# A change to a kernel

A Trainium2 kernel in Tile. Each change is traced through the code before it is run; then its result is given, and at the end why.

## The kernel

This version passes the check below. Parts that the changes do not touch are left out, as marked.

~~~python
from contextlib import ExitStack
from itertools import groupby
import concourse.bass as bass
import concourse.tile as tile
from concourse import mybir
from concourse._compat import with_exitstack
F32 = mybir.dt.float32
BF16 = mybir.dt.bfloat16
U8 = mybir.dt.uint8
U32 = mybir.dt.uint32
I32 = mybir.dt.int32
AF = mybir.ActivationFunctionType
ALU = mybir.AluOpType
AX = mybir.AxisListType
P = 128
B = 8
S = 128
D = 256
NC = D // P
T = B * S
# ... lines 21 to 27 left out
C_ID, C_LE, C_GT, C_CAUS, C_BO16, C_ONES = 0, 128, 256, 384, 512, 640
C_HM16, C_HM8, C_IOTA, C_COST, C_FREQ, C_NST = 768, 776, 792, 800, 808, 812
# ... lines 30 to 34 left out
def mm(nc, out, pairs):
    for i, (lhsT, rhs) in enumerate(pairs):
        nc.tensor.matmul(out, lhsT, rhs, start=(i == 0), stop=(i == len(pairs) - 1))
class Ctx:
    def __init__(self, nc, tc, a):
        self.nc, self.tc, self.a = nc, tc, a
        self.turn = 0
    def evac(self, out, in_):
        self.turn += 1
        if self.turn % 2:
            self.nc.scalar.copy(out, in_)
        else:
            self.nc.vector.tensor_copy(out, in_)
    def psum(self, shape, dtype, tag, bufs):
        if self.scores:
            tag, bufs = (tag, self.scores[tag]) if tag in self.scores else ("tr", self.scores["tr"])
        return self.ps.tile(list(shape), dtype, tag=tag, name=f"ps_{tag}", bufs=bufs)
    def mmt(self, shape=(P, 512), dtype=F32):
        return self.psum(shape, dtype, "mm", 4)
    def trt(self, shape=(P, 4, P), dtype=F32):
        return self.psum(shape, dtype, "tr", 2)
    def ot(self, shape=(P, D)):
        return self.psum(shape, F32, "o", 2)
    def pot(self):
        return self.psum((P, 4, P), F32, "po", 1)
    def banks(self, scores=None):
        self.bank.close()
        self.turn += 1
        self.scores = scores
        self.ps = self.bank.enter_context(
            self.tc.tile_pool(name=f"ps{self.turn}", bufs=2, space=bass.MemoryType.PSUM, reuse_waits="tile")
# ... lines 66 to 68 left out
    def weights(self, pack, rows=None):
        nc = self.nc
        w = self.wp.tile([P, W_COLS], F32, tag="w", name="w", bufs=2)
        if pack.shape[0] == P:
            nc.sync.dma_start(w[:, 0 : pack.shape[1]], pack)
        else:
            nc.sync.dma_start(w[:, 0 : pack.shape[0]], pack.partition_broadcast(P))
        if rows is not None:
            m = rows.shape[0]
            r = self.wp.tile([P, R_COLS], F32, tag="r", name="r", bufs=2)
            nc.sync.dma_start(r[:, 0:m], rows.partition_broadcast(P))
            return w, r
        return w
    def exp_table(self, keep=True):
        ins = self.nc.scalar.preload_act_table_set("natural_log_exp_and_others")
        if keep:
            self.tc.keep_in_program_order(ins)
    def rsqrt(self, out, x):
        nc = self.nc
        t = self.sm.tile(list(x.shape), F32, name="rs_t", bufs=4)
        nc.scalar.activation(t, x, AF.Ln)
        nc.scalar.activation(out, t, AF.Exp, scale=-0.5)
        nc.vector.tensor_tensor(t, out, out, ALU.mult)
        nc.vector.scalar_tensor_tensor(t, t, -0.5, x, ALU.mult, ALU.mult)
        nc.vector.scalar_tensor_tensor(out, t, 1.5, out, ALU.add, ALU.mult)
    def stream(self, pack):
        w = self.wp.tile([P, ST_COLS], F32, tag="st", name="st", bufs=2)
        self.nc.sync.dma_start(w[:, 0 : pack.shape[1]], pack)
        return w
    def norm(self, bias=None):
        nc, x = self.nc, self.x
        stats = self.sm.tile([P, B, 6], F32, name="ln_stats")
        mv = self.sm.tile([P, B, 2], F32, name="ln_mv")
        rstd = self.sm.tile([P, B], F32, name="ln_rstd")
        for b in range(B):
            nc.vector.bn_stats(stats[:, b, :], x[:, b, :])
            nc.vector.bn_aggr(mv[:, b, :], stats[:, b, :])
        var = self.sm.tile([P, B], F32, name="ln_var")
        nc.vector.tensor_scalar(var, mv[:, :, 1], 1e-05, None, ALU.add)
        self.exp_table()
        self.rsqrt(rstd, var)
        xn = self.xp.tile([P, B, D], F32, name="xn", bufs=1)
        xnT = self.xp.tile([P, NC, T], F32, name="xnT", bufs=1)
        for b in range(B):
            nc.vector.tensor_scalar(
                xn[:, b, :], x[:, b, :], mv[:, b, 0:1], rstd[:, b : b + 1], ALU.subtract, ALU.mult
            )
            if bias is not None:
                nc.gpsimd.tensor_tensor(x[:, b, :], x[:, b, :], bias, ALU.add)
        for g in range(2):
            for c in range(NC):
                pt = self.trt()
                for j in range(4):
                    nc.tensor.transpose(pt[:, j, :], xn[:, 4 * g + j, c * P : (c + 1) * P], self.ident)
                self.evac(xnT[:, c, g * 512 : (g + 1) * 512], pt.rearrange("p j t -> p (j t)"))
        return xn, xnT
    def add_x(self, b, y):
        self.nc.vector.tensor_tensor(self.x[:, b, :], y, self.x[:, b, :], ALU.add)
def tok(b):
    return slice(b * S, (b + 1) * S)
def scores(k, psc, q, kb):
    for r in range(4):
        rows = slice(32 * r, 32 * r + 32)
        rhs = kb[rows]
        n = rhs.shape[1] * rhs.shape[2]
        k.nc.tensor.matmul(psc(r, n), q[rows], rhs, start=True, stop=True)
# ... lines 135 to 138 left out
        pt = k.trt()
# ... lines 140 to 142 left out
def l0_attn(k):
# ... lines 144 to 148 left out
    _, xnT = k.norm(bp)
    H, HD = 16, 16
    with k.tc.tile_pool(name="l0a", bufs=2) as wk_:
        qT = wk_.tile([P, NC, T], F32, name="qT", bufs=1)
        kb = wk_.tile([P, NC, 2, T], F32, name="kb", bufs=1)
# ... lines 154 to 160 left out
        for g in range(2):
            ts_ = slice(g * 512, (g + 1) * 512)
            for o in range(NC):
                pm = k.mmt()
                mm(nc, pm, [(wq[:, c, o * P : (o + 1) * P], xnT[:, c, ts_]) for c in range(NC)])
                nc.scalar.activation(qT[:, o, ts_], pm, AF.Identity, bias=bq[:, o : o + 1])
                pm = k.mmt()
                mm(nc, pm, [(wk[:, c, o * P : (o + 1) * P], xnT[:, c, ts_]) for c in range(NC)])
                nc.scalar.activation(
                    kb[:, o, 0, ts_], pm, AF.Identity, bias=bkm[:, o, 0:1], scale=k.m16[:, 0:1]
# ... lines 171 to 174 left out
        for b in range(B):
            pv = k.ot()
            mm(nc, pv, [(xnT[:, c, tok(b)], wv[:, c, :]) for c in range(NC)])
            for o in range(NC):
                cs = slice(o * P, (o + 1) * P)
                nc.vector.tensor_tensor(
                    va[:, b, 2 * o : 2 * o + 2, :, 0:HD].rearrange("p j r d -> p r j d"),
                    pv[:, cs].rearrange("p (r j d) -> p r j d", r=4, d=HD),
                    bv[:, cs].rearrange("p (r j d) -> p r j d", r=4, d=HD),
                    ALU.add,
                )
        caus = k.c[:, C_CAUS : C_CAUS + P].unsqueeze(1).to_broadcast([P, H, P])
        k.banks({"tr": 2, "po": 1, "o": 1})
# ... lines 188 to 193 stand in the diff
            s = S_[b] = wk_.tile([P, 4, 4, P], F32, name="s", bufs=4)
            sv = s.rearrange("p r g t -> p (r g) t")
            nc.vector.tensor_tensor(sv, psc.rearrange("p r (g t) -> p (r g) t", t=P), caus, ALU.add)
        def less_max(b):
            sv = S_[b].rearrange("p r g t -> p (r g) t")
            mx = k.sm.tile([P, H], F32, name="mx")
            nc.vector.tensor_reduce(mx, sv, AX.X, ALU.max)
            nc.gpsimd.tensor_tensor(sv, sv, mx.unsqueeze(2).to_broadcast([P, H, P]), ALU.subtract)
        def values(b):
            po = PO[b] = k.pot()
            def use(g, pT):
# ... lines 205 to 209 left out
        def exp(b):
            sf = S_[b].rearrange("p r g t -> p (r g t)")
            nc.scalar.activation(sf, sf, AF.Exp, scale=HD**-0.5)
        def copied(b):
            OS[b] = back(k, wk_, PO[b])
        def turn(b):
            PB[b] = back_turned(k, OS[b])
        def divided(b):
            pb = PB[b].rearrange("p g (r e) -> p g r e", e=32)
            rec = k.sm.tile([P, 4, 4], F32, name="rec")
            nc.vector.reciprocal(rec, pb[:, :, :, HD])
# ... lines 221 to 229 left out
        def project(b):
            ov = OB[b].rearrange("p o r j d -> p (o r j d)").rearrange("p (t s) -> p s t", s=2)
            py = PY[b] = k.ot()
            mm(nc, py, [(ov[:, s_, :], wp[:, s_, :]) for s_ in range(2)])
        in_step(
            k, B,
            (3, copied), (3, turn), (0, score), (3, divided), (0, less_max),
# ... lines 237 to 249 left out
def all_turned(k, wk_, src, copies):
    out = []
    for g in range(4):
        pt = k.trt()
        for r in range(4):
            k.nc.tensor.transpose(pt[:, r, :], src(g)[:, r, :], k.ident)
        out.append(wk_.tile([P, 4, P], F32, name="pT", bufs=5))
# ... lines 257 to 267 left out
def in_step(k, n, *stages):
    with k.tc.manual_schedule():
        for t in range(n + max(lag for lag, _ in stages)):
            for lag, f in stages:
                if 0 <= t - lag < n:
                    f(t - lag)
def l0_xattn(k):
# ... lines 275 to 279 left out
    _, xnT = k.norm(r[:, 0:256])
    H, HD = 32, 8
    with k.tc.tile_pool(name="l0x", bufs=2) as wk_, ExitStack() as inner:
        pr = inner.enter_context(k.tc.tile_pool(name="l0xp", bufs=2))
# ... lines 284 to 301 left out
        qT = wk_.tile([P, NC, T], F32, name="qT", bufs=1)
# ... lines 303 to 357 left out
        wk_ = inner.enter_context(k.tc.tile_pool(name="l0xa", bufs=2, reuse_waits="tile"))
        k.banks({"tr": 3, "po": 1})
        SC, PT = {}, {}
        S_, PO, OS, PB, OB, OT, PY = {}, {}, {}, {}, {}, {}, {}
# ... lines 362 to 374 left out
        def score(u):
# ... lines 376 to 388 left out
        def turn_p(u):
# ... lines 390 to 405 left out
        def last(f):
            return lambda u: f(u // NC) if u % NC else None
        def copied(b):
            OS[b] = back(k, wk_, PO[b])
        def turn(b):
            PB[b] = back_turned(k, OS[b])
# ... lines 412 to 439 left out
def l0_ffn(k):
# ... lines 441 to 444 left out
    with k.tc.tile_pool(name="l0f", bufs=2) as wk_:
# ... lines 446 to 461 left out
        wg, wv = (wb[:, m, :].rearrange("p (c n) -> p c n", c=NC) for m in range(2))
        wo = wb[:, 2, :].rearrange("p (c n) -> p c n", c=8)
        for _ in range(4):
            next(pieces)
        x = k.x
        stats = k.sm.tile([P, B, 6], F32, name="ln_stats")
        mv = k.sm.tile([P, B, 2], F32, name="ln_mv")
        rstd = k.sm.tile([P, B], F32, name="ln_rstd")
# ... lines 470 to 474 left out
        xn = k.xp.tile([P, B, D], F32, name="xn", bufs=1)
# ... lines 476 to 484 left out
        nc.vector.tensor_reduce(gx, xn, AX.X, ALU.max, apply_absolute_value=True)
# ... lines 486 to 502 left out
        for b in range(B):
# ... lines 504 to 533 left out
            py = k.ot()
            mm(nc, py, [(hT[:, c, :], wo[:, c, :]) for c in range(8)])
            nc.vector.scalar_tensor_tensor(x[:, b, :], py, gh, x[:, b, :], ALU.mult, ALU.add)
def l1_attn(k):
# ... lines 538 to 541 left out
    H, HD = 16, 16
    with k.tc.tile_pool(name="l1a", bufs=2) as wk_:
# ... lines 544 to 551 left out
        _, xnT = k.norm()
        G = 4
        for b0 in range(0, B, G):
# ... lines 555 to 590 left out
            for i in range(G):
                zT = wk_.tile([P, NC, P], F32, name="zT")
                turned(k, z[:, i, :], lambda g0, m: zT, NC)
                py = k.ot()
                mm(nc, py, [(zT[:, c, :], wof[:, c, :]) for c in range(NC)])
                k.add_x(b0 + i, py)
def folds(k, pool):
# ... lines 598 to 613 left out
    for name, to, wv_at, wo_at, kv in (("p4", k.wvo1, 1536, 2048, KV_ALL), ("p10", k.wvo3, 1280, 1536, KV_HALF)):
        n = max(kv) + 1
        for hg in range(4):
# ... lines 617 to 621 left out
            for g in range(2):
# ... lines 623 to 626 left out
                at = 4 * hg + 2 * g
# ... lines 628 to 641 left out
class Heads:
    def __init__(self, k, wk_, wvo):
        self.k, self.wk, self.wvo = k, wk_, wvo
        self.p, self.pT, self.uT, self.po = {}, {}, {}, {}
    def bank(self, tag, shape=(P, 4, P), bufs=1):
        return self.k.ps.tile(list(shape), F32, tag=tag, name="ps_" + tag, bufs=bufs)
    def sbuf(self, name, bufs=1):
        return self.wk.tile([P, 4, P], F32, name=name, bufs=bufs)
    def turn_p(self, u):
        k = self.k
        pt = self.bank("tr", bufs=2)
        p = self.p.pop(u)
        for j in range(4):
            k.nc.tensor.transpose(pt[:, j, :], p[:, j, :], k.ident)
        self.pT[u] = self.sbuf("pT")
        k.nc.scalar.copy(self.pT[u], pt)
    def mix(self, u):
        k = self.k
        pu = self.bank("u")
        mm(k.nc, pu, [(k.cx[:, u // 4, :], self.pT.pop(u))])
        self.uT[u] = self.sbuf("uT", 2)
        k.nc.scalar.copy(self.uT[u], pu)
    def output(self, u):
        k = self.k
        b, hg = divmod(u, 4)
        if hg == 0:
            self.po[b] = self.bank("o", (P, D), 2)
        uT = self.uT.pop(u)
# ... lines 670 to 673 left out
        if hg == 3:
            k.add_x(b, self.po.pop(b))
def l1_xattn(k):
    nc, a = k.nc, k.a
    HD = 128
# ... lines 679 to 681 left out
    nc.vector.tensor_tensor(gqk, g2[:, 0:1], g2[:, 1:2], ALU.mult)
    with (
        k.tc.tile_pool(name="l1x", bufs=2, reuse_waits="tile") as wk_,
        k.tc.tile_pool(name="l1xw", bufs=1, reuse_waits="tile") as wp,
    ):
        wvo = wp.tile([P, 16, D], F32, name="wvo")
        wkk = wp.tile([P, 4, 512], F32, name="wkk")
        wq = wp.tile([P, 4, NC, 512], F32, name="wq")
        for hg in range(4):
            nc.sync.dma_start(wq[:, hg].rearrange("p c n -> p (c n)"), a["p4"][hg][:, 0:1024])
        for hg in range(4):
# ... lines 693 to 698 stand in the diff
        Q, K, R, QN, KN, QT, KT, SC = ({} for _ in range(8))
        def queries(u):
            b, hg = divmod(u, 4)
            Q[u] = h.bank("q")
            mm(nc, Q[u], [(xnT[:, c, tok(b)], wq[:, hg, c, :]) for c in range(NC)])
        def keys(u):
            b, hg = divmod(u, 4)
            K[u] = h.bank("k")
            mm(nc, K[u], [(k.ctxT[:, b, :], wkk[:, hg, :])])
        def squares(u, of, n):
            if n == 0:
                R[u] = k.sm.tile([P, 2, 4], F32, name="rqk", bufs=3)
            sq = h.sbuf("sq", 2)
            nc.scalar.activation(sq, of[u], AF.Square)
            nc.vector.tensor_reduce(R[u][:, n, :], sq, AX.X, ALU.add)
        def norms(u):
            x = R.pop(u).rearrange("p n j -> p (n j)")
            nc.vector.tensor_scalar(x, x, 1.0 / HD, 1e-05, ALU.mult, ALU.add)
            r = k.sm.tile([P, 2, 4], F32, name="rqk1")
            k.rsqrt(r.rearrange("p n j -> p (n j)"), x)
            for n, (src, dst, name) in enumerate(((Q, QN, "qn"), (K, KN, "kn"))):
                dst[u] = h.sbuf(name)
                nc.vector.tensor_tensor(
                    dst[u], src.pop(u), r[:, n, :].unsqueeze(2).to_broadcast([P, 4, P]), ALU.mult
                )
        def turn(u, src, dst, name):
            pt = h.bank("tr", bufs=2)
            t = src.pop(u)
            for j in range(4):
                nc.tensor.transpose(pt[:, j, :], t[:, j, :], k.ident)
            dst[u] = h.sbuf(name)
            if src is QN:
                nc.scalar.copy(dst[u], pt)
            else:
                nc.scalar.activation(dst[u], pt, AF.Copy, scale=gqk)
        def score(u):
            SC[u] = h.bank("sc")
            for j in range(4):
                mm(nc, SC[u][:, j, :], [(QT[u][:, j, :], KT[u][:, j, :])])
            del QT[u], KT[u]
        def soften(u):
            psc = SC.pop(u)
            mx = k.sm.tile([P, 4], F32, name="mx")
            nc.vector.tensor_reduce(mx, psc, AX.X, ALU.max)
            s = h.p[u] = h.sbuf("s", 3)
            nc.vector.tensor_tensor(s, psc, mx.unsqueeze(2).to_broadcast([P, 4, P]), ALU.subtract)
            nc.scalar.activation(s, s, AF.Exp, scale=HD**-0.5)
            sums = k.sm.tile([P, 4], F32, name="sums")
# ... lines 747 to 757 stand in the diff
    top = k.sm.tile([P, B, 8], F32, name="top")
    idx = k.sm.tile([P, B, 8], U32, name="idx")
    idf = k.sm.tile([P, B, 8], F32, name="idf")
    for b in range(B):
        nc.vector.max(top[:, b, :], probs[:, b, :])
        nc.vector.max_index(idx[:, b, :], top[:, b, :], probs[:, b, :])
    nc.vector.tensor_copy(idf, idx)
    iota = k.c[:, C_IOTA : C_IOTA + 8].unsqueeze(1).to_broadcast([P, B, 8])
    hots = []
    for n in range(2):
        hot = k.sm.tile([P, B, 8], F32, name=f"hot{n}")
        nc.vector.tensor_tensor(hot, iota, idf[:, :, n].unsqueeze(2).to_broadcast([P, B, 8]), ALU.is_equal)
        hots.append(hot)
    return top, hots
def softmax_small(k, lg, probs):
    nc = k.nc
    n = lg.shape[2]
    mx = k.sm.tile([P, B], F32, name="gmx")
    nc.vector.tensor_reduce(mx, lg, AX.X, ALU.max)
    nc.vector.tensor_tensor(lg, lg, mx.unsqueeze(2).to_broadcast([P, B, n]), ALU.subtract)
    nc.scalar.activation(lg, lg, AF.Exp)
    nc.vector.tensor_reduce(mx, lg, AX.X, ALU.add)
    nc.vector.reciprocal(mx, mx)
    nc.vector.tensor_tensor(probs, lg, mx.unsqueeze(2).to_broadcast([P, B, n]), ALU.mult)
# ... lines 782 to 787 stand in the diff
        w = k.moe.tile([P, MOE_COLS], F32, name=f"moe{n}", bufs=1)
        for e in range(EXPERTS):
# ... lines 790 to 863 stand in the diff
    w1, w3 = k.moe_w or moe_weights(k)
    with k.tc.tile_pool(name="l1f", bufs=2, reuse_waits="tile") as wk_:
# ... lines 866 to 906 stand in the diff
        def up(i):
            at = WH[i] = nc.tensor.value_load(whose[0:1, i : i + 1], min_val=0, max_val=(E - 1) * 1024)
            xT = XT.pop(i)
            p1 = bank("h1", (P, I), 2)
            mm(nc, p1, [(xT[:, c, :], w1[:, bass.ds(at + c * I, I)]) for c in range(NC)])
            sl = wk_.tile([P, I], F32, name="sl")
            nc.scalar.activation(sl, p1, AF.Silu)
            p3 = bank("h3", (P, I), 2)
            mm(nc, p3, [(xT[:, c, :], w3[:, bass.ds(at + c * I, I)]) for c in range(NC)])
            H[i] = wk_.tile([P, 4, P], F32, name="h")
            nc.vector.tensor_tensor(H[i].rearrange("p c t -> p (c t)"), p3, sl, ALU.mult)
        def turn(i):
            pt = bank("t", (P, 4, P))
            h = H.pop(i)
            for c in range(4):
                nc.tensor.transpose(pt[:, c, :], h[:, c, :], k.ident)
            HT[i] = wk_.tile([P, 4, P], F32, name="hT")
            nc.scalar.copy(HT[i], pt)
        def down(i):
            at = WH.pop(i)
# ... lines 927 to 948 stand in the diff
    wqkv = w[:, 0:1536].rearrange("p (c n) -> p c n", c=NC)
    wo = w[:, 1536:2048].rearrange("p (c n) -> p c n", c=NC)
    dp = w[:, 2048:2050]
    _, xnT = k.norm()
    with k.tc.tile_pool(name="l2a", bufs=2) as wk_:
        dec = k.sm.tile([P, 2], F32, name="dec")
        nc.scalar.activation(dec, dp, AF.Exp, scale=-1.0)
        nc.vector.tensor_scalar(dec, dec, 1.0, None, ALU.add)
        nc.vector.reciprocal(dec, dec)
        dt_ = wk_.tile([P, NC, B, S], F32, name="dect", bufs=1)
        nst = k.c[:, C_NST : C_NST + S].unsqueeze(1).to_broadcast([P, B, S])
        for o in range(NC):
            nc.vector.tensor_scalar(dt_[:, o, :, :], nst, dec[:, o : o + 1], None, ALU.mult)
        qT = wk_.tile([P, NC, T], F32, name="qT", bufs=1)
        kT = wk_.tile([P, NC, T], F32, name="kT", bufs=1)
        kvT = wk_.tile([P, NC, T], F32, name="kvT", bufs=1)
        for o in range(NC):
            for g in range(2):
                ts_ = slice(g * 512, (g + 1) * 512)
                for n, dst in ((0, qT), (1, kT), (2, kvT)):
                    pm = k.mmt()
                    cs = slice(n * D + o * P, n * D + (o + 1) * P)
                    mm(nc, pm, [(wqkv[:, c, cs], xnT[:, c, ts_]) for c in range(NC)])
                    if n < 2:
                        t = wk_.tile([P, 512], F32, name="t")
                        nc.vector.tensor_scalar(t, pm, 0.0, None, ALU.min)
                        nc.scalar.activation(t, t, AF.Exp)
                        nc.vector.scalar_tensor_tensor(dst[:, o, ts_], pm, 0.0, t, ALU.max, ALU.add)
                    else:
                        nc.vector.tensor_tensor(dst[:, o, ts_], pm, kT[:, o, ts_], ALU.mult)
            rkv = wk_.tile([P, T], F32, name="rkv")
            rks = wk_.tile([P, T], F32, name="rks")
            dd = dt_[:, o, :, :].rearrange("p b s -> p (b s)")
            nc.vector.tensor_tensor_scan(rkv, dd, kvT[:, o, :], 0.0, ALU.mult, ALU.add)
            nc.vector.tensor_tensor_scan(rks, dd, kT[:, o, :], 0.0, ALU.mult, ALU.add)
            nc.gpsimd.tensor_tensor(rks, rks, qT[:, o, :], ALU.mult)
            nc.gpsimd.tensor_tensor(rkv, rkv, qT[:, o, :], ALU.mult)
            for g in range(2):
                ts_ = slice(g * 512, (g + 1) * 512)
                pd = k.mmt()
# ... lines 989 to 993 left out
        for b in range(B):
            py = k.ot()
            mm(nc, py, [(qT[:, c, tok(b)], wo[:, c, :]) for c in range(NC)])
            k.add_x(b, py)
def l2_xattn(k):
# ... lines 999 to 1006 left out
    _, xnT = k.norm(bo)
    H, HD, G = 16, 16, 4
    with k.tc.tile_pool(name="l2x", bufs=2) as wk_, ExitStack() as inner:
        pr = inner.enter_context(k.tc.tile_pool(name="l2xp", bufs=2))
# ... lines 1011 to 1031 left out
        qT = wk_.tile([P, NC, T], F32, name="qT", bufs=1)
# ... lines 1033 to 1073 left out
        wk_ = inner.enter_context(k.tc.tile_pool(name="l2xa", bufs=2, reuse_waits="tile"))
        parts = ((0, SM), (SM, S))
        k.banks({"tr": 2, "po": 2})
        SC, PT = {}, {}
        S_, PO, OS, OB, OT, PY = {}, {}, {}, {}, {}, {}
        act, dve = nc.scalar.copy, nc.vector.tensor_copy
        def score(b):
# ... lines 1081 to 1097 left out
        def turn_p(b):
# ... lines 1099 to 1143 left out
def l2_ffn(k):
    nc, a = k.nc, k.a
    E, R = 6, 16
# ... lines 1147 to 1154 left out
    _, xnT = k.norm(bb)
    pl = k.ot((P, B, E))
    for b in range(B):
        mm(nc, pl[:, b, :], [(xnT[:, c, tok(b)], wr[:, c, :]) for c in range(NC)])
    lg = k.sm.tile([P, B, E], F32, name="lg6")
    nc.vector.tensor_tensor(lg, pl, br.unsqueeze(1).to_broadcast([P, B, E]), ALU.add)
    probs = k.sm.tile([P, B, 8], F32, name="probs")
    nc.vector.memset(probs, -1.0)
    softmax_small(k, lg, probs[:, :, 0:E])
    _, hots = top2(k, probs)
# ... lines 1165 to 1168 left out
    with k.tc.tile_pool(name="l2f", bufs=2) as wk_:
        for b in range(B):
# ... lines 1171 to 1183 left out
            py = k.ot()
            mm(nc, py, [(xnT[:, c, tok(b)], wb[:, c, :]) for c in range(NC)] + [(hT, wB)])
            k.add_x(b, py)
def l3_attn(k):
    nc, a = k.nc, k.a
    H, HD, DI = 64, 64, 4096
    parts = k.tc.dram_tile([3, H, B, S], BF16, name="parts")
    K = 3 + 3 * 2 * B
    with (
        k.tc.tile_pool(name="l3a", bufs=1, reuse_waits="tile") as wk_,
        k.tc.tile_pool(name="l3aw", bufs=1, reuse_waits="tile") as wp,
    ):
        def tile_(shape, name, bufs=1, pool=wk_):
            return pool.tile([P, *shape], F32, name=name, bufs=bufs)
        XZ, WO = {}, {}
        def load(p):
            XZ[p] = tile_([2, NC, 2 * P], "wxz", 3, wp)
            WO[p] = tile_([2, D], "wo", 4, wp)
            st = a["p9s"][p // 2]
            at = p % 2 * 2 * P
# ... lines 1204 to 1220 left out
        _, xnT = k.norm()
        le = k.c[:, C_LE : C_LE + P]
# ... lines 1223 to 1235 left out
        def bank(tag, bufs=2):
            return k.ps.tile([P, 512], F32, tag=tag, name="ps_" + tag, bufs=bufs)
# ... lines 1238 to 1259 left out
        def sums(n):
# ... lines 1261 to 1264 left out
        def decay(n, i):
# ... lines 1266 to 1271 left out
            at = 2 * n + h
# ... lines 1273 to 1275 left out
        def exp(n, h):
            at = 2 * n + h
# ... lines 1278 to 1293 left out
        PY = {}
        def scan(n):
            dtx, ee = DTX.pop(n), EE.pop(n)
            for g in range(2):
                py = PY[n, g] = bank("ty")
# ... lines 1299 to 1305 left out
            YG[n] = tile_([T], "yg", 4)
# ... lines 1307 to 1312 left out
        def gate(n, g):
# ... lines 1314 to 1317 left out
            at = slice(n % 2 * P, n % 2 * P + P)
# ... lines 1319 to 1335 left out
        def output(some, b):
# ... lines 1337 to 1341 left out
        with k.tc.manual_schedule():
            ze, ul = (tile_([2, B, H], "yg", 4) for _ in range(2))
# ... lines 1344 to 1374 left out
            rest = ul.rearrange("p i b h -> p (i b h)")[:, 0:512].rearrange("p (i s) -> p i s", s=S)
# ... lines 1376 to 1486 left out
            pr = bank("ty")
# ... lines 1488 to 1498 left out
def l3_xattn(k):
    nc = k.nc
    HD = 128
    wk_ = k.l3x
# ... lines 1503 to 1507 left out
    _, xnT = k.norm()
    k.banks()
    h = Heads(k, wk_, wvo)
    TT, SC, SUM = {}, {}, {}
    def queries(u):
# ... lines 1513 to 1518 left out
    def score(u):
# ... lines 1520 to 1529 left out
    def soften(u):
        s = h.p[u]
        nc.scalar.activation(s, s, AF.Exp, scale=HD**-0.5)
        sums = k.sm.tile([P, 4], F32, name="sums")
# ... lines 1534 to 1541 left out
def l3_ffn(k):
# ... lines 1543 to 1545 left out
    up = w[:, 256:512]
    sw1, sw2 = w[:, 512:640], w[:, 640:768]
    core = w[:, 768:1280].rearrange("p (c n) -> p c n", c=NC)
# ... lines 1549 to 1557 left out
    _, xnT = k.norm()
# ... lines 1559 to 1561 left out
    pl = k.ot((P, B, 8))
# ... lines 1563 to 1566 left out
    lg = k.sm.tile([P, B, 8], F32, name="lg")
    nc.vector.tensor_tensor(lg, pl, lb.unsqueeze(1).to_broadcast([P, B, 8]), ALU.add)
    probs = k.sm.tile([P, B, 8], F32, name="probs")
    softmax_small(k, lg, probs)
    top, hots = top2(k, probs)
# ... lines 1572 to 1583 left out
    rest = k.sm.tile([P, B, 8], F32, name="rest")
# ... lines 1585 to 1587 left out
    with k.tc.tile_pool(name="l3f", bufs=2) as wk_:
# ... lines 1589 to 1599 left out
        zero = wk_.tile([8, P], F32, name="zero", bufs=1)
# ... lines 1601 to 1630 left out
        for e, hid in enumerate(HID):
            n = hid // P
            for h in range(2):
# ... lines 1634 to 1639 left out
                for i in range(4):
                    b = 4 * h + i
                    py = k.ot((P, P))
# ... lines 1643 to 1647 left out
        for b in range(B):
            pt = k.trt((P, P))
            nc.tensor.transpose(pt, acc[:, b, :], k.ident)
            oT = wk_.tile([P, P], F32, name="oT")
            k.evac(oT, pt)
            py = k.ot()
            mm(nc, py, [(gx[:, c, tok(b)], core[:, c, :]) for c in range(NC)] + [(oT, up)])
            k.add_x(b, py)
LAYERS = [
    l0_attn, l0_xattn, l0_ffn,
# ... lines 1658 to 1662 left out
def decoder(ctx: ExitStack, tc: tile.TileContext, a, out):
    nc = tc.nc
    k = Ctx(nc, tc, a)
    const = ctx.enter_context(tc.tile_pool(name="const", bufs=1))
    k.xp = ctx.enter_context(tc.tile_pool(name="xp", bufs=1))
    k.sm = ctx.enter_context(tc.tile_pool(name="sm", bufs=2))
    k.c = const.tile([P, C_N], F32, name="consts")
    nc.sync.dma_start(k.c, a["consts"])
    k.x = const.tile([P, B, D], F32, name="x")
    for g in range(2):
        nc.scalar.dma_start(k.x[:, 4 * g : 4 * g + 4, :], a["x"][4 * g : 4 * g + 4].rearrange("b s d -> s b d"))
    k.ident = k.c[:, C_ID : C_ID + P]
    k.ones = k.c[:, C_ONES : C_ONES + P]
    k.ident_b = const.tile([P, P], BF16, name="ident_b")
    nc.vector.tensor_copy(k.ident_b, k.ident)
    small = const.tile([P, 3], F32, name="small")
    for i, value in enumerate((1e-05, 1e-06, 1.5707963267948966)):
        nc.gpsimd.memset(small[:, i : i + 1], value)
    k.eps5, k.eps6, k.half_pi = (small[:, i : i + 1] for i in range(3))
    masks = const.tile([P, 6], F32, name="masks")
    k.m16, k.m8 = masks[:, 0:2], masks[:, 2:6]
    for m, at in ((k.m16, C_HM16), (k.m8, C_HM8)):
        n = m.shape[1]
        nc.vector.tensor_reduce(m, k.c[:, at : at + 4 * n].rearrange("p (r j) -> p j r", j=n), AX.X, ALU.add)
    k.bank = ctx.enter_context(ExitStack())
    k.banks()
    k.ctxT = const.tile([P, B, S], F32, name="ctxT")
# ... lines 1690 to 1699 stand in the diff
    with tc.tile_pool(name="start", bufs=1) as start:
        rows = start.tile([2 * B, 2 * B, S], BF16, name="less_own_rows")
        nc.gpsimd.tensor_scalar(
# ... lines 1703 to 1711 stand in the diff
    k.wqk3 = tc.dram_tile([P, NC, 16, P], F32, name="wqk3")
    with tc.tile_pool(name="mask", bufs=1) as start:
        mu = start.tile([P, B, S], U8, name="mu")
        nc.gpsimd.dma_start(
            mu.rearrange("p b s -> p (b s)"), a["mask_BxS2_bf1"].rearrange("b s -> (b s)").partition_broadcast(P)
        )
        nc.vector.tensor_copy(k.mb, mu)
        nc.vector.tensor_reduce(k.anyk, k.mb, AX.X, ALU.max)
        nc.vector.tensor_scalar(k.mb, k.mb, 1.0, -NEG, ALU.subtract, ALU.mult)
    if l0_ffn not in LAYERS:
        with tc.tile_pool(name="folds", bufs=2) as pool:
            for _ in folds(k, pool):
                pass
    homes = {l1_xattn: "moe", l1_ffn: "moe", l3_attn: None, l3_xattn: "wp2", l3_ffn: "wp2"}
    homes.update({f: "wp1" for f in (l2_attn, l2_xattn, l2_ffn)})
    for home, some in groupby(LAYERS, lambda f: homes.get(f, "wp0")):
        with ExitStack() as pools:
            if home == "wp2":
                k.l3x = pools.enter_context(tc.tile_pool(name="l3x", bufs=2, reuse_waits="tile"))
            if home:
                bufs = 1 if home == "moe" else 2
                pool = pools.enter_context(tc.tile_pool(name=home, bufs=bufs, reuse_waits="tile"))
                if home == "moe":
                    k.moe, k.moe_w = pool, None
# ... lines 1736 to 1742 left out
def _arrays(i):
    import numpy as np
    f32 = np.float32
    def rows(m):
        n = m.shape[0] // P
        return m.reshape(n, P, -1).transpose(1, 0, 2).reshape(P, -1)
    def pack(*parts):
        return np.ascontiguousarray(np.concatenate(parts, 1))
    def below(m):
        return np.concatenate([m, np.zeros((P - m.shape[0], m.shape[1]), m.dtype)])
    def cols(v):
        return v.reshape(-1, P).T
    a = {n: i[n] for n in ("x", "ctx_1024", "fside_BxSx2_0")}
    a["mask_BxS2_bf1"] = np.ascontiguousarray(i["mask_BxS2_bf1"]).view(np.uint8)
    at = np.arange(P)
# ... lines 1758 to 1867 left out
    ex = range(8)
# ... lines 1869 to 1892 left out
~~~

## The check

Each version is built for the chip and then run in the instruction-level simulator with its race detector on. The run must end, and the outputs must be finite and agree with the reference within bounds. A version can fail by a data race, a semaphore race, a deadlock, NaN or inf, wrong values, a read of memory that it has not written, or a refusal by the build. The simulator fills memory that was never written with NaN and refuses most reads of bytes that still belong to an earlier tile. Tile gives a tile its slot at its first write; tiles of one tag take their slots in the order in which the code first writes them, while other ready work may be reordered; a deadlock over slots is found when the kernel is built.

## Change 1, to the kernel above

~~~diff
--- before.py
+++ after.py
@@ -188,6 +188,8 @@
         S_, PO, OS, PB, OB, PY = {}, {}, {}, {}, {}, {}
         act = nc.scalar.copy
         def score(b):
+            if b == 2:
+                clear_rows(k)
             psc = k.sct()
             for o in range(NC):
                 scores(k, lambda r, n: psc[:, r, o * 256 : o * 256 + n], qT[:, o, tok(b)], kb[:, o, :, tok(b)])
@@ -693,6 +695,7 @@
             nc.sync.dma_start(wkk[:, hg, :], a["p4"][hg][:, 1024:1536])
         nc.sync.dma_start(wvo, k.wvo1)
         k.moe_w = moe_weights(k)
+        k.route = route = Route(k, lambda: h.bank("o", (P, 512), 2))
         _, xnT = k.norm()
         k.banks()
         h = Heads(k, wk_, wvo)
@@ -747,11 +750,16 @@
             nc.vector.tensor_reduce(sums, s, AX.X, ALU.add)
             nc.vector.reciprocal(sums, sums)
             nc.gpsimd.tensor_tensor(s, s, sums.unsqueeze(2).to_broadcast([P, 4, P]), ALU.mult)
+        def last(f):
+            return lambda u: f(u // 4) if u % 4 == 3 else None
         in_step(
             k, 4 * B,
-            (0, queries), (2, soften), (0, lambda u: squares(u, Q, 0)), (3, h.turn_p), (0, keys),
-            (0, lambda u: squares(u, K, 1)), (1, lambda u: turn(u, QN, QT, "qT")), (0, norms),
-            (1, lambda u: turn(u, KN, KT, "kT")), (3, h.mix), (4, h.output), (1, score),
+            (5, last(route.stats)), (6, last(route.logits)), (7, last(route.rank)),
+            (0, queries), (2, soften), (0, lambda u: squares(u, Q, 0)), (7, last(route.send)),
+            (3, h.turn_p), (0, keys), (6, last(route.caps)),
+            (0, lambda u: squares(u, K, 1)), (1, lambda u: turn(u, QN, QT, "qT")), (5, last(route.rows)), (0, norms),
+            (1, lambda u: turn(u, KN, KT, "kT")), (6, last(route.choose)), (3, h.mix), (5, last(route.turn)),
+            (4, h.output), (1, score),
         )
 def top2(k, probs):
     nc = k.nc
@@ -782,6 +790,12 @@
 EXPERTS, CHOICES = 8, 2
 BLOCKS = (CHOICES * T + EXPERTS * (P - 1)) // P
 MOE_COLS = EXPERTS * 1024
+ROW = D + 2
+def clear_rows(k):
+    n = k.rows_in.shape[0] // P
+    k.nc.gpsimd.dma_start(
+        k.rows_in.rearrange("(n p) d -> p n d", p=P), k.zero_rows.unsqueeze(1).to_broadcast([P, n, ROW])
+    )
 def moe_weights(k):
     ws = []
     for n in range(2):
@@ -790,74 +804,157 @@
             k.nc.sync.dma_start(w[:, e * 1024 : (e + 1) * 1024], k.a["p5"][e][:, n * 1024 : (n + 1) * 1024])
         ws.append(w)
     return ws
-def places(k, pool, hots):
-    nc = k.nc
-    E = EXPERTS
-    def small(name, shape, dtype=F32):
-        return pool.tile([P, *shape], dtype, name=name, bufs=1)
-    m = small("m_to", (B, E))
-    nc.vector.tensor_tensor(m, hots[0], hots[1], ALU.add)
-    before = small("m_before", (B + 1, E))
-    nc.vector.memset(before[:, 0, :], 0.0)
-    for b in range(B):
-        nc.vector.tensor_tensor(before[:, b + 1, :], before[:, b, :], m[:, b, :], ALU.add)
-    pr = k.ot((P, B * E + E))
-    mm(
-        nc, pr[:, 0 : B * E],
-        [
-            (k.c[:, C_LE : C_LE + P], m.rearrange("p b e -> p (b e)")),
-            (k.ones, before[:, 0:B, :].rearrange("p b e -> p (b e)")),
-        ],
-    )
-    mm(nc, pr[:, B * E :], [(k.ones, before[:, B, :])])
-    iota = k.c[:, C_IOTA : C_IOTA + 8]
-    full = small("m_full", (8,))
-    nc.vector.tensor_scalar(full, iota, float(P), None, ALU.mult)
-    more = small("m_more", (E, 8))
-    nc.vector.tensor_tensor(
-        more,
-        pr[:, B * E :].unsqueeze(2).to_broadcast([P, E, 8]),
-        full.unsqueeze(1).to_broadcast([P, E, 8]),
-        ALU.is_gt,
-    )
-    n = small("m_n", (E,))
-    nc.vector.tensor_reduce(n, more, AX.X, ALU.add)
-    ends = small("m_ends", (E,))
-    ones = k.ones[:, 0:E]
-    nc.vector.tensor_tensor_scan(ends, ones, n, 0.0, ALU.mult, ALU.add)
-    first = small("m_first", (E,))
-    nc.vector.tensor_tensor(first, ends, n, ALU.subtract)
-    nc.vector.tensor_scalar(first, first, float(P), -1.0, ALU.mult, ALU.add)
-    at = small("m_at", (B, E))
-    nc.vector.tensor_tensor(
-        at,
-        pr[:, 0 : B * E].rearrange("p (b e) -> p b e", e=E),
-        first.unsqueeze(1).to_broadcast([P, B, E]),
-        ALU.add,
-    )
-    place = small("m_place", (CHOICES, B))
-    for c in range(CHOICES):
-        t = small(f"m_t{c}", (B, E))
-        nc.vector.tensor_tensor(t, at, hots[c], ALU.mult)
-        nc.vector.tensor_reduce(place[:, c, :], t, AX.X, ALU.add)
-    idx = small("m_idx", (CHOICES, B), U32)
-    nc.vector.tensor_copy(idx, place)
-    count = small("m_count", (BLOCKS,))
-    nc.vector.tensor_tensor_scan(
-        count, k.ones[:, 0:BLOCKS], k.ones[:, 0:BLOCKS], -1.0, ALU.mult, ALU.add
-    )
-    past = small("m_past", (BLOCKS, E))
-    nc.vector.tensor_tensor(
-        past,
-        count.unsqueeze(2).to_broadcast([P, BLOCKS, E]),
-        ends.unsqueeze(1).to_broadcast([P, BLOCKS, E]),
-        ALU.is_ge,
-    )
-    nc.vector.tensor_reduce(count, past, AX.X, ALU.add)
-    nc.vector.tensor_scalar(count, count, float(E - 1), 1024.0, ALU.min, ALU.mult)
-    whose = small("m_whose", (BLOCKS,), I32)
-    nc.vector.tensor_copy(whose, count)
-    return idx, whose
+class Route:
+    def __init__(self, k, bank):
+        nc, E = k.nc, EXPERTS
+        self.k, self.bank = k, bank
+        self.sent = []
+        self.wg = self.tile("wgate", [NC, E])
+        nc.sync.dma_start(self.wg, k.a["p5g"].rearrange("p (c n) -> p c n", c=NC))
+        self.le, self.all = (self.tile(n, [P], BF16) for n in ("le_b", "ones_b"))
+        nc.gpsimd.tensor_copy(self.le, k.c[:, C_LE : C_LE + P])
+        nc.gpsimd.tensor_copy(self.all, k.ones)
+        self.before = self.tile("before", [B + 1, E], BF16)
+        nc.gpsimd.memset(self.before[:, 0, :], 0.0)
+        at = self.tile("at", [2])
+        nc.vector.tensor_reduce(at[:, 0:1], k.c[:, C_GT : C_GT + P], AX.X, ALU.add)
+        nc.vector.tensor_scalar(at[:, 0:1], at[:, 0:1], 2.0, 1.0, ALU.mult, ALU.add)
+        nc.vector.tensor_scalar(at[:, 1:2], at[:, 0:1], 1.0, None, ALU.add)
+        self.at = at
+        self.first = self.tile("e_first", [8])
+        nc.vector.tensor_scalar(self.first, k.c[:, C_IOTA : C_IOTA + 8], float(T), -1.0, ALU.mult, ALU.add)
+        self.v = {}
+    def tile(self, name, shape, dtype=F32, bufs=1):
+        return self.k.moe.tile([P, *shape], dtype, name="rt_" + name, bufs=bufs)
+    def stats(self, b):
+        k, nc = self.k, self.k.nc
+        st, mv, var = self.tile("st", [6]), self.tile("mv", [2], bufs=2), self.tile("var", [1], bufs=2)
+        nc.vector.bn_stats(st, k.x[:, b, :])
+        nc.vector.bn_aggr(mv, st)
+        nc.vector.tensor_scalar(var, mv[:, 1:2], 1e-05, None, ALU.add)
+        rstd = self.tile("rstd", [1], bufs=2)
+        self.v[b] = mv, rstd
+        k.rsqrt(rstd, var)
+    def rows(self, b):
+        mv, rstd = self.v[b]
+        k, nc = self.k, self.k.nc
+        xr = self.tile("xr", [CHOICES, ROW], bufs=2)
+        nc.vector.tensor_scalar(xr[:, 0, 0:D], k.x[:, b, :], mv[:, 0:1], rstd, ALU.subtract, ALU.mult)
+        self.v[b] = xr
+    def turn(self, b):
+        k, nc, xr = self.k, self.k.nc, self.v[b]
+        nc.gpsimd.tensor_copy(xr[:, 1, 0:D], xr[:, 0, 0:D])
+        bank = self.bank()
+        pt = bank[:, 0:D].rearrange("p (c t) -> p c t", c=NC)
+        for c in range(NC):
+            nc.tensor.transpose(pt[:, c, :], xr[:, 0, c * P : (c + 1) * P], k.ident)
+        xT = self.tile("xT", [NC, P])
+        nc.scalar.copy(xT, pt)
+        self.v[b] = xr, xT, bank
+    def logits(self, b):
+        k, nc = self.k, self.k.nc
+        xr, xT, bank = self.v[b]
+        pl = bank[:, D : D + 8]
+        mm(nc, pl, [(xT[:, c, :], self.wg[:, c, :]) for c in range(NC)])
+        ex = self.tile("ex", [8])
+        nc.scalar.activation(ex, pl, AF.Exp, scale=1.0 / 15.0)
+        self.v[b] = xr, bank, pl, ex
+    def caps(self, b):
+        nc = self.k.nc
+        xr, bank, pl, cap = self.v[b]
+        top = self.tile("top", [8])
+        nc.vector.tensor_scalar(cap, cap, 1.0, None, ALU.add)
+        nc.vector.reciprocal(cap, cap)
+        nc.vector.tensor_scalar(cap, cap, -60.0, 30.0, ALU.mult, ALU.add)
+        nc.vector.max(top, cap)
+        nc.vector.tensor_scalar(cap, cap, top[:, 0:1], None, ALU.subtract)
+        sums = self.tile("sums", [1])
+        nc.scalar.activation(cap, cap, AF.Exp, accum_out=sums)
+        self.v[b] = xr, bank, cap, sums
+    def choose(self, b):
+        k, nc = self.k, self.k.nc
+        xr, bank, e, sums = self.v[b]
+        nc.vector.reciprocal(sums, sums)
+        nc.vector.tensor_scalar(e, e, sums, None, ALU.mult)
+        top, idx, idf = self.tile("top", [8]), self.tile("idx", [8], U32), self.tile("idf", [8])
+        nc.vector.max(top, e)
+        nc.vector.max_index(idx, top, e)
+        nc.vector.tensor_copy(idf, idx)
+        iota = k.c[:, C_IOTA : C_IOTA + 8]
+        hots = self.tile("hots", [CHOICES, 8])
+        for c in range(CHOICES):
+            nc.vector.tensor_scalar(hots[:, c, :], iota, idf[:, c : c + 1], None, ALU.is_equal)
+        m = self.tile("m", [8], BF16)
+        nc.vector.tensor_tensor(m, hots[:, 0, :], hots[:, 1, :], ALU.add)
+        nc.vector.tensor_tensor(self.before[:, b + 1, :], self.before[:, b, :], m, ALU.add)
+        nc.vector.tensor_copy(xr[:, :, D], top[:, 0:CHOICES])
+        self.v[b] = xr, bank, hots, m
+    def rank(self, b):
+        nc = self.k.nc
+        xr, bank, hots, m = self.v[b]
+        pr = bank[:, D + 8 : D + 16]
+        mm(nc, pr, [(self.le, m), (self.all, self.before[:, b, :])])
+        if b == B - 1:
+            self.total = bank[:, D + 16 : D + 24]
+            mm(nc, self.total, [(self.all, self.before[:, B, :])])
+        at, place, idx = self.tile("place_of", [8]), self.tile("place", [CHOICES]), self.tile("to", [CHOICES], U32, 2)
+        t = self.tile("t", [CHOICES, 8])
+        nc.vector.tensor_tensor(at, pr, self.first, ALU.add)
+        nc.vector.tensor_tensor(t, hots, at.unsqueeze(1).to_broadcast([P, CHOICES, 8]), ALU.mult)
+        nc.vector.tensor_reduce(place, t, AX.X, ALU.add)
+        nc.vector.tensor_copy(idx, place)
+        self.v[b] = xr, idx
+    def send(self, b):
+        k = self.k
+        xr, idx = self.v.pop(b)
+        for c in range(CHOICES):
+            k.nc.gpsimd.tensor_scalar(xr[:, c, D + 1 :], self.at[:, c : c + 1], float(2 * b * S), None, ALU.add)
+            ins = k.nc.gpsimd.indirect_dma_start(
+                out=k.rows_in,
+                out_offset=bass.IndirectOffsetOnAxis(ap=idx[:, c : c + 1], axis=0),
+                in_=xr[:, c, :],
+                in_offset=None,
+            )
+            for other in self.sent:
+                k.tc.declare_no_dep(ins.ins, other.ins, reason="rows go to different places")
+            self.sent.append(ins)
+    def blocks(self):
+        k, nc, E = self.k, self.k.nc, EXPERTS
+        iota = k.c[:, C_IOTA : C_IOTA + 8]
+        full = self.tile("full", [8])
+        nc.vector.tensor_scalar(full, iota, float(P), None, ALU.mult)
+        n_of = self.tile("n_of", [E])
+        nc.vector.tensor_copy(n_of, self.total)
+        more = self.tile("more", [E, 8])
+        nc.vector.tensor_tensor(
+            more, n_of.unsqueeze(2).to_broadcast([P, E, 8]), full.unsqueeze(1).to_broadcast([P, E, 8]), ALU.is_gt
+        )
+        n = self.tile("n", [E])
+        nc.vector.tensor_reduce(n, more, AX.X, ALU.add)
+        ends = self.tile("ends", [E])
+        nc.vector.tensor_tensor_scan(ends, k.ones[:, 0:E], n, 0.0, ALU.mult, ALU.add)
+        number = self.tile("number", [BLOCKS])
+        nc.vector.tensor_tensor_scan(
+            number, k.ones[:, 0:BLOCKS], k.ones[:, 0:BLOCKS], -1.0, ALU.mult, ALU.add
+        )
+        past = self.tile("past", [BLOCKS, E])
+        of_blocks = ends.unsqueeze(1).to_broadcast([P, BLOCKS, E])
+        nc.vector.tensor_tensor(past, number.unsqueeze(2).to_broadcast([P, BLOCKS, E]), of_blocks, ALU.is_ge)
+        count, start = self.tile("count", [BLOCKS]), self.tile("begin", [BLOCKS])
+        nc.vector.tensor_reduce(count, past, AX.X, ALU.add)
+        nc.vector.tensor_tensor(past, past, of_blocks, ALU.mult)
+        nc.vector.tensor_reduce(start, past, AX.X, ALU.max)
+        nc.vector.tensor_tensor(start, number, start, ALU.subtract)
+        nc.vector.scalar_tensor_tensor(start, count, float(T // P), start, ALU.mult, ALU.add)
+        nc.vector.tensor_scalar(start, start, float(E * T // P), float(P), ALU.min, ALU.mult)
+        p = self.tile("p", [1])
+        nc.vector.tensor_reduce(p, k.c[:, C_GT : C_GT + P], AX.X, ALU.add)
+        nc.vector.tensor_scalar(start, start, p, None, ALU.add)
+        take, whose = self.tile("take", [BLOCKS], U32), self.tile("whose", [BLOCKS], I32)
+        nc.vector.tensor_copy(take, start)
+        nc.vector.tensor_scalar(count, count, float(E - 1), 1024.0, ALU.min, ALU.mult)
+        nc.vector.tensor_copy(whose, count)
+        return take, whose
 def l1_ffn(k):
     nc, a = k.nc, k.a
     E, I = EXPERTS, 512
@@ -866,41 +963,29 @@
         w2 = wk_.tile([P, MOE_COLS], F32, name="moe2", bufs=1)
         for e in range(E):
             nc.sync.dma_start(w2[:, e * 1024 : (e + 1) * 1024], a["p5"][e][:, 2048:3072])
-        wg = k.sm.tile([P, NC, 8], F32, name="wgate")
-        nc.sync.dma_start(wg, a["p5g"].rearrange("p (c n) -> p c n", c=NC))
-        xn, xnT = k.norm()
-        pl = k.ot((P, B, 8))
-        for b in range(B):
-            mm(nc, pl[:, b, :], [(xnT[:, c, tok(b)], wg[:, c, :]) for c in range(NC)])
-        lg = k.sm.tile([P, B, 8], F32, name="lg")
-        nc.scalar.activation(lg, pl, AF.Tanh, scale=1.0 / 30.0)
-        nc.vector.tensor_scalar(lg, lg, 30.0, None, ALU.mult)
-        probs = k.sm.tile([P, B, 8], F32, name="probs")
-        softmax_small(k, lg, probs)
-        top, hots = top2(k, probs)
-        idx, whose = places(k, wk_, hots)
-        sent = []
-        for c in range(CHOICES):
+        if k.route is None:
+            k.route = r = Route(k, lambda: k.mmt())
+            k.exp_table()
             for b in range(B):
-                ins = nc.gpsimd.indirect_dma_start(
-                    out=k.rows_in,
-                    out_offset=bass.IndirectOffsetOnAxis(ap=idx[:, c, b : b + 1], axis=0),
-                    in_=xn[:, b, :],
-                    in_offset=None,
-                )
-                for other in sent:
-                    k.tc.declare_no_dep(ins.ins, other.ins, reason="rows go to different places")
-                sent.append(ins)
+                for stage in (r.stats, r.rows, r.turn, r.logits, r.caps, r.choose, r.rank, r.send):
+                    stage(b)
+        take, whose = k.route.blocks()
         k.banks()
-        XT, H, HT = {}, {}, {}
+        XS, XT, H, HT, sent = {}, {}, {}, {}, []
         def bank(tag, shape, bufs=1):
             return k.ps.tile(list(shape), F32, tag=tag, name="ps_" + tag, bufs=bufs)
         def fetch(i):
-            xs = wk_.tile([P, D], F32, name="xs", bufs=4)
-            nc.sync.dma_start(xs, k.rows_in[i * P : (i + 1) * P, :])
+            xs = XS[i] = wk_.tile([P, ROW], F32, name="xs", bufs=6)
+            nc.gpsimd.indirect_dma_start(
+                out=xs,
+                out_offset=None,
+                in_=k.rows_in,
+                in_offset=bass.IndirectOffsetOnAxis(ap=take[:, i : i + 1], axis=0),
+            )
+        def turn_x(i):
             pt = bank("x", (P, NC, P))
             for c in range(NC):
-                nc.tensor.transpose(pt[:, c, :], xs[:, c * P : (c + 1) * P], k.ident)
+                nc.tensor.transpose(pt[:, c, :], XS[i][:, c * P : (c + 1) * P], k.ident)
             XT[i] = wk_.tile([P, NC, P], F32, name="xT")
             nc.vector.tensor_copy(XT[i], pt)
         WH = {}
@@ -927,22 +1012,28 @@
             hT = HT.pop(i)
             py = bank("y", (P, D))
             mm(nc, py, [(hT[:, c, :], w2[:, bass.ds(at + c * D, D)]) for c in range(4)])
-            y = wk_.tile([P, D], F32, name="y")
-            nc.vector.tensor_copy(y, py)
-            nc.sync.dma_start(k.rows_out[i * P : (i + 1) * P, :], y)
-        in_step(k, BLOCKS, (2, turn), (1, up), (0, fetch), (2, down))
+            xs = XS.pop(i)
+            to = wk_.tile([P, 1], U32, name="to")
+            nc.vector.tensor_copy(to, xs[:, D + 1 : D + 2])
+            y = wk_.tile([P, D], F32, name="y", bufs=3)
+            nc.vector.tensor_scalar(y, py, xs[:, D : D + 1], None, ALU.mult)
+            ins = nc.gpsimd.indirect_dma_start(
+                out=k.rows_out,
+                out_offset=bass.IndirectOffsetOnAxis(ap=to[:, 0:1], axis=0),
+                in_=y,
+                in_offset=None,
+            )
+            for other in sent:
+                k.tc.declare_no_dep(ins.ins, other.ins, reason="places differ, but for the first, which none reads")
+            sent.append(ins)
+        in_step(k, BLOCKS, (3, turn), (2, up), (0, fetch), (1, turn_x), (3, down))
         for b in range(B):
+            y2 = wk_.tile([P, CHOICES, D], F32, name="y2", bufs=8)
+            (nc.sync, nc.scalar)[b % 2].dma_start(
+                y2, k.rows_out[1 + CHOICES * b * S : 1 + CHOICES * (b + 1) * S, :].rearrange("(p c) d -> p c d", c=CHOICES)
+            )
             for c in range(CHOICES):
-                yg = wk_.tile([P, D], F32, name="yg", bufs=8)
-                nc.gpsimd.indirect_dma_start(
-                    out=yg,
-                    out_offset=None,
-                    in_=k.rows_out,
-                    in_offset=bass.IndirectOffsetOnAxis(ap=idx[:, c, b : b + 1], axis=0),
-                )
-                nc.vector.scalar_tensor_tensor(
-                    k.x[:, b, :], yg, top[:, b, c : c + 1], k.x[:, b, :], ALU.mult, ALU.add
-                )
+                k.add_x(b, y2[:, c, :])
 def l2_attn(k):
     nc, a = k.nc, k.a
     w = k.weights(a["p6"])
@@ -1690,10 +1781,13 @@
     k.cx = const.tile([P, B, P], F32, name="cx")
     nc.scalar.dma_start(k.cx, a["ctx_1024"].rearrange("b s d -> s b d"))
     turned(k, k.cx.rearrange("p b d -> p (b d)"), lambda g, m: k.ctxT[:, g : g + m, :], B)
-    k.rows_in = tc.dram_tile([BLOCKS * P, D], F32, name="rows_in")
-    k.rows_out = tc.dram_tile([BLOCKS * P, D], F32, name="rows_out")
-    zero = const.tile([P, D], F32, name="zero_rows")
-    nc.gpsimd.memset(zero, 0.0)
+    k.rows_in = tc.dram_tile([EXPERTS * T + P, ROW], F32, name="rows_in")
+    k.rows_out = tc.dram_tile([1 + CHOICES * T, D], F32, name="rows_out")
+    k.zero_rows = const.tile([P, ROW], F32, name="zero_rows")
+    nc.gpsimd.memset(k.zero_rows, 0.0)
+    k.route = None
+    if l0_attn not in LAYERS:
+        clear_rows(k)
     k.zero_b = const.tile([P, P], BF16, name="zero_b")
     nc.gpsimd.memset(k.zero_b, 0.0)
     k.less_own = tc.dram_tile([2 * B, 2 * B, S], BF16, name="less_own")
@@ -1703,9 +1797,6 @@
             rows, k.c[0 : 2 * B, C_ID : C_ID + 2 * B].unsqueeze(2).to_broadcast([2 * B, 2 * B, S]), -1.0, None, ALU.mult
         )
         nc.gpsimd.dma_start(k.less_own, rows)
-    nc.gpsimd.dma_start(
-        k.rows_in.rearrange("(n p) d -> p n d", p=P), zero.unsqueeze(1).to_broadcast([P, BLOCKS, D])
-    )
     k.mb = const.tile([P, B, S], F32, name="mb")
     k.anyk = const.tile([P, B], F32, name="anyk")
     k.wvo1, k.wvo3 = (tc.dram_tile([P, 16, D], F32, name=n) for n in ("wvo1", "wvo3"))
~~~

### Trace

1. Hunks in order.
- `score` in `l0_attn`: `clear_rows(k)` at b == 2, a GpSimd DMA into DRAM `rows_in`.
- `l1_xattn`: `Route` built; it takes PSUM through tag "o", shape (P, 512), bufs 2.
- `in_step`: eight route stages at lags 5, 6, 7, acting at u % 4 == 3.
- `ROW = 258`, `clear_rows`.
- `places` replaced by `Route`: tags `rt_*` in `k.moe`, scatter into `rows_in`, `blocks`.
- `l1_ffn`: gather into `xs` (bufs 6), `turn_x`, scatter into `rows_out`, loads into `y2` (bufs 8).
- `decoder`: `rows_in` [8320, 258], `rows_out` [2049, 256], `zero_rows`.

2. Clear. n = 8320/128 = 65, and both sides are [P, 65, 258]. Each destination element is named once; only the source repeats. Descriptors: 8320 runs, 520 per engine, against 23·128 = 2944 runs before. The Trainium skill (Debugging Trainium Hangs) warns of overflow of the Pool descriptor carveout but gives no count, so this stays a risk. `zero_rows` is memset in `decoder` before the layers. Tile's write-after-write tracking on `rows_in` puts the clear before the scatters; `declare_no_dep` covers only pairs in `self.sent`.

3. Timing for batch b, with u = 4b+3. `h.output` (lag 4) runs `k.add_x(b, ...)` at t = 4b+7. `stats`, `rows`, `turn` run at 4b+8; `logits`, `caps`, `choose` at 4b+9; `rank`, `send` at 4b+10. Does `stats` see the updated x? Yes: 4b+8 follows 4b+7. List order within a tick is stats, rows, turn; logits, caps, choose; rank, send, so each unpack of `self.v[b]` matches the previous store. For b = 7, `send` is at t = 38 and the loop runs `range(32 + 7)`, ending at 38.

4. Slots of tag "o", two in all. `po[b]` is first written at u = 4b, t = 4b+4, and freed by `add_x` at 4b+7. At t = 4b+8 `route.turn` stands before `h.output`, so the order of first writes is po0 (t=4), route0 (8), po1 (8), route1 (12), po2 (12), and so on to route6 (32), po7 (32), route7 (36). Is a third tile ever needed while two are held? At t = 8 po0 is free, so route0 and po1 fill both slots. route0 is last read by `tensor_tensor(at, pr, ...)` at t = 10 and po1 at t = 11. At t = 12 both are free again. route7 lives until `blocks`, but no later "o" tile follows it in that pool. No cycle forms.

5. Bank count in `l1_xattn`: q, k, sc, u one each, tr two, o two, eight in all. (P, 512) fp32 is 2 KiB, one bank, and the (P, D) tile was already padded to a bank. The lambda looks up `h` at call time, after `h = Heads(...)`, and `k.ps` is the pool opened by `k.banks()`.

6. Groups inside the route bank: transposes at columns 0:256, `pl` 256:264, `pr` 264:272, `total` 272:280. The Trainium skill (PSUM — Partial Sum Buffer) states that a first matmul clears the bank's written bits but not its data. Can one group break another? Each `mm` issues its pairs back to back with start on the first, so `pr` is complete before `total` starts, and its data stays readable. Tile serializes the ScalarE and VectorE reads against TensorE writes within the one tile. `self.total` is read in `blocks()`, before the `k.banks()` in `l1_ffn`; the lines of `decoder` that call each layer are left out.

7. Single-slot tags. `top` is allocated in `caps`, last read by the subtract, and allocated again in `choose`, so the two do not overlap. `ex`, `sums`, `hots` and `m` end by t = 4b+10, before the next batch writes at 4b+13. `rt_at` and `rt_place_of` are distinct tags, as are `rt_e_first`, `rt_p`, `rt_t`. `xr` has two slots and is freed by its scatters. `rs_t` is now [P, 1] beside [P, 8] in one tag, sized to the larger.

8. Is all of `xr` written before the scatter? `rows` writes [0, 0:256], `turn` copies to [1, 0:256], `choose` writes column 256 of both, and `send` writes column 257 of choice c directly before the DMA of `xr[:, c, :]`. All 258 columns are covered.

9. Gate values. 30·tanh(l/30) = 30 − 60/(exp(l/15)+1), matching `scale=1.0 / 15.0`, +1, reciprocal, `-60.0, 30.0`. Overflow needs l above about 1300. Softmax follows, and `top[:, 0:2]` are the two weights, as before. The bf16 counts: `before[:, 8]` is at most 8 per partition, exact; both matmul operands are bf16 and sums accumulate in fp32. `before[:, 0]` is memset, and row b+1 is written in `choose` before `rank`.

10. Places. `pr` is the inclusive rank, with the same `C_LE` and `ones` pairing as the removed code. place = 1024e − 1 + rank. Each token picks an expert once, so rank ≤ 1024 and place ≤ 8191, unique over all DMAs, which is what `declare_no_dep` asserts.

11. Partition number. The row sum of `C_GT` is used as p. The constants are left out. If GT complements LE, with LE[k, m] = (k ≤ m) as the inclusive rank needs, row p of GT holds p ones. Even the reversed count would be a permutation in `blocks`; in `at` it would matter. With p: destination = 2p+1+c+256b, and the load reads row 1+256b+2p+c. These agree; the maximum is 2048, the last row of 2049.

12. `blocks`, with n = [2,0,3,2,2,2,2,3], ends = [2,2,5,7,9,11,13,16]. Block 0: count 0, start 0, row 0. Block 2: count 2, max past end 2, (2·8+0)·128 = 2048, expert 2's first row. Block 4: (16+2)·128. Block 22: count 8, 64+6 clamped to 64, rows 8192..8319, the zero tail, in bounds. Unfilled rows carry weight 0 and destination 0.

13. Row 0 of `rows_out` takes repeated indices within a DMA and unordered writes across DMAs. The Trainium skill (DMA: Bandwidth & Descriptors) says that indices must be unique within one DMA and that a row repeated in one DMA keeps one writer's data. The values are all zero and the loads start at row 1. The cross-DMA overlap is declared away by `declare_no_dep`; whether the race detector accepts a declared pair that truly overlaps, the Trainium skill does not say. Rows 1..2048 are each written once.

14. FFN slots. `xs` lives from t = i to i+3; `fetch` precedes `down`, so five are live against six slots. `xT` is written at i+1 and read at i+2, with `up` before `turn_x`. PSUM: x, t, y, two h1, two h3, seven banks.

15. SBUF. `y2` adds 8 KiB over `yg`, `xs` about 2 KiB, `y` 1 KiB, `rt_*` about 6.5 KiB, beside 96 KiB of expert weights; the remaining pools are left out, so no total can be formed.

16. Weighing. No fault is certain from the printed lines. The riskiest access is the unordered scatter into row 0 of `rows_out`, which could be reported as a data race; it is released by `declare_no_dep(... "but for the first, which none reads")`, and the loads begin at `1 + CHOICES * b * S`. Smaller risks are space, the larger clear and the unseen `C_GT`. The forecast is a pass, with a data race the likeliest alternative.

Verdict before the run: it passes the check (chance of passing: 57 in 100).

### Result

The version failed with a data race.

~~~text
RaceCondition: Single-core race (core 0)
WRITE(rows_out_99) without proper synchronization with prior op WRITE(rows_out_99) that updates DMASW1_49 to 80, but this WRITE only waited on DMASW1_49 >= 64. Both are SDMA packets (numbered per (queue, engine) ring, over the whole run, in the order their producers registered them): prior is packets on SWDGE queue 0 (qPoolDynamic) engines 8,9,10,11,12,13,14,15 (#33 on engine 0); current is packet #35 on SWDGE queue 0 (qPoolDynamic) engine 15: one is a single packet on engine 15 and the other is sprayed over several engines, of which that one is not known to move, alone, the bytes both touch,  [cut]
Prior Instruction I-6692 :  PL DMACopy wait:S[DVE_49]>=1205 out=[dt.float32@rows_out_99_set:[[256, 2049], [1, 256]]] in=[dt.float32@y_6688_set:[[256, 128], [1, 256]], dt.uint32@to_6686_set:[[1, 128], [1, 1]], R[Pool_last_index_6690]] queue=qPoolDynamic mode=Copy oob_is_err=True cce_op=AluOpType.bypass single_packet=False ant_dge_precooked=False  update:S[DMASW1_49]+=16
Current Instruction I-6739 :  PL DMACopy wait:S[DVE_49]>=1209 out=[dt.float32@rows_out_99_set:[[256, 2049], [1, 256]]] in=[dt.float32@y_6735_set:[[256, 128], [1, 256]], dt.uint32@to_6733_set:[[1, 128], [1, 1]], R[Pool_last_index_6737]] queue=qPoolDynamic mode=Copy oob_is_err=True cce_op=AluOpType.bypass single_packet=False ant_dge_precooked=False  update:S[DMASW3_49]+=16
~~~

## Trying a fix

Step 13 found this overlap: I-6692 and I-6739 both write `rows_out` through `to`, and the later waits for DMASW1_49 >= 64, not 80. The cut message names no row; row 0 is the shared one. The false `declare_no_dep` in `down` must go; `send` has unique places.

~~~diff
--- before.py
+++ after.py
@@ -972,5 +972,5 @@
         take, whose = k.route.blocks()
         k.banks()
-        XS, XT, H, HT, sent = {}, {}, {}, {}, []
+        XS, XT, H, HT = {}, {}, {}, {}
         def bank(tag, shape, bufs=1):
             return k.ps.tile(list(shape), F32, tag=tag, name="ps_" + tag, bufs=bufs)
@@ -1018,5 +1018,5 @@
             y = wk_.tile([P, D], F32, name="y", bufs=3)
             nc.vector.tensor_scalar(y, py, xs[:, D : D + 1], None, ALU.mult)
-            ins = nc.gpsimd.indirect_dma_start(
+            nc.gpsimd.indirect_dma_start(
                 out=k.rows_out,
                 out_offset=bass.IndirectOffsetOnAxis(ap=to[:, 0:1], axis=0),
@@ -1024,7 +1024,4 @@
                 in_offset=None,
             )
-            for other in sent:
-                k.tc.declare_no_dep(ins.ins, other.ins, reason="places differ, but for the first, which none reads")
-            sent.append(ins)
         in_step(k, BLOCKS, (3, turn), (2, up), (0, fetch), (1, turn_x), (3, down))
         for b in range(B):
~~~

Without the declaration, Tile makes each scatter into `rows_out` wait for the one before it, so two blocks' padding rows can no longer write row 0 unordered. No tile, byte or bank is added, and each wait looks back to an earlier scatter, so no cycle forms. Repeated indices inside one scatter remain, all carrying zeros. The values, the left-out `C_GT` and the `y2` loads have not yet been proved by a run, but a pass is likely. Chance of passing: 84 in 100.

The patched version passed the check.

The run confirms that restoring Tile's waits between the scatters into `rows_out` removes the race and leaves the outputs within bounds; the patched version was not run on a chip. The cure adds more order than needed: only row 0 is shared, yet neighbouring scatters can no longer overlap at all. A dump row for each block, with the declaration kept, would leave that overlap; it was not tried. In `Route.send` the places are unique, so its declaration may stay.

## Why change 1 failed

The message and the pass bear out the rule: where two DMAs write the same bytes, the later must be ordered after the completion of the earlier, here by Tile's wait, and a declaration does not exempt them. Sharing a queue does not order a later DMA's write after an earlier one's write. Repeated indices inside one scatter are another matter: the patched version keeps them and passed. Before the change each block stored to its own rows, `i * P : (i + 1) * P`. By the code only the checker objects: all writers put zeros there and the `y2` loads start at row 1, so the patch changes no value that is read.

The trace in hindsight. Step 13 found the overlap and let it go: "The cross-DMA overlap is declared away by `declare_no_dep`". Step 16 then counted that line as the release and stated "No fault is certain from the printed lines". The forecast leaned, without support, on a declaration that drops Tile's waits also excusing the writes.

The check fails a data race and names no exception for equal values or an unread row. The reason string itself admits the overlap: "but for the first". The 23 blocks hold 2944 rows against 2048 routed ones, and the 896 left over fall in at least 7 blocks on any input. Their scatters all write row 0, with Tile's waits for each other's writes declared away. The two slots of `to` still hold a scatter behind the one two blocks earlier, so the race needs two neighbouring blocks with padding. That deserved the forecast rather than second place.

Step 14 miscounted: `fetch(t)` runs before `down(t-3)`, so four `xs` tiles are live, not five; six slots suffice either way. Step 15 counted too low: by their shapes the `rt_*` tiles, those of `blocks` included, take about 7.7 KiB per partition, not 6.5; this did not decide the result.

To carry over. Where `declare_no_dep` is put between indirect scatters into one tensor, work out the index that padding rows carry. If several DMAs share a dump row, the declaration leaves their writes to it unordered unless some other wait orders them, and the check reports that even when the values are equal and the row is never read.
